# A change to a kernel

A Trainium2 kernel in raw Bass for eight cores. Each change is traced through the code before it is run; then its result is given, and at the end why.

## The inputs

From the reference program:

~~~python
kernel_name = 'mk_seq_preln_d1_jaxref_1024_0ae786'
def setup_inputs(seed: int = 0):
    np.random.seed(seed)
    _w = jnp.asarray
    def _L0_attn_setup():
        import jax, jax.numpy as jnp
        import numpy as np
        DIMS = 1024
        STATE = 2 * DIMS
        EPS = 1e-08
        def _rmsnorm(v, scale):
            d = v.shape[-1]
            n = jnp.sqrt(jnp.sum(v * v, axis=-1, keepdims=True)) * d ** (-0.5)
            return scale * v / (n + EPS)
        key = jax.random.key(seed)
        ks = jax.random.split(key, 5)
        x = jax.random.normal(ks[0], (4, 2048, DIMS), dtype=jnp.float32)
        ls_scale = jnp.ones((DIMS // 2,), dtype=jnp.float32)
        rs_scale = jnp.ones((DIMS // 2,), dtype=jnp.float32)
        split_scale = jnp.full((DIMS,), 0.1, dtype=jnp.float32)
        sk = (1.0 / DIMS) ** 0.5
        Wk = jax.random.uniform(ks[1], (DIMS, STATE), jnp.float32, -sk, sk)
        Wugg = jax.random.uniform(ks[2], (DIMS, 3 * STATE), jnp.float32, -sk, sk)
        so = (1.0 / STATE) ** 0.5
        Wout = jax.random.uniform(ks[3], (STATE, DIMS), jnp.float32, -so, so)
        return {'x': x, 'ls_scale': ls_scale, 'rs_scale': rs_scale, 'split_scale': split_scale, 'Wk': Wk, 'Wugg': Wugg, 'Wout': Wout}
    _L0_attn_in = _L0_attn_setup()
    def _L0_ffn_setup():
        import jax, jax.numpy as jnp
        import numpy as np
        D_MODEL, D_FF, N_EXPERTS, TOP_K = (1024, 4096, 4, 2)
        B, S = (4, 2048)
        key = jax.random.key(seed)
        ks = jax.random.split(key, 7)
        s_r = 1.0 / np.sqrt(D_MODEL)
        s_f = 1.0 / np.sqrt(D_FF)
        return {'x': jax.random.normal(ks[0], (B, S, D_MODEL), dtype=jnp.float32), 'Wr': jax.random.uniform(ks[1], (D_MODEL, N_EXPERTS), jnp.float32, -s_r, s_r), 'br': jnp.zeros((N_EXPERTS,), jnp.float32), 'W1': jax.random.uniform(ks[2], (N_EXPERTS, D_MODEL, D_FF), jnp.float32, -s_r, s_r), 'b1': jax.random.uniform(ks[3], (N_EXPERTS, D_FF), jnp.float32, -s_r, s_r), 'W2': jax.random.uniform(ks[4], (N_EXPERTS, D_FF, D_MODEL), jnp.float32, -s_f, s_f), 'b2': jax.random.uniform(ks[5], (N_EXPERTS, D_MODEL), jnp.float32, -s_f, s_f)}
    _L0_ffn_in = _L0_ffn_setup()
    _d = {
        "L0_attn_x": _L0_attn_in["x"],
        "L0_attn_ls_scale": _L0_attn_in["ls_scale"],
        "L0_attn_rs_scale": _L0_attn_in["rs_scale"],
        "L0_attn_split_scale": _L0_attn_in["split_scale"],
        "L0_attn_Wk": _L0_attn_in["Wk"],
        "L0_attn_Wugg": _L0_attn_in["Wugg"],
        "L0_attn_Wout": _L0_attn_in["Wout"],
        "L0_ffn_Wr": _L0_ffn_in["Wr"],
        "L0_ffn_br": _L0_ffn_in["br"],
        "L0_ffn_W1": _L0_ffn_in["W1"],
        "L0_ffn_b1": _L0_ffn_in["b1"],
        "L0_ffn_W2": _L0_ffn_in["W2"],
        "L0_ffn_b2": _L0_ffn_in["b2"],
    }
    _x0 = _d["L0_attn_x"]
    _d["L0_attn_x"] = jax.random.normal(jax.random.fold_in(jax.random.key(seed), 1), (8, 4096, 1024), dtype=_x0.dtype)
    del _x0
    return _d
~~~

## The kernel

This version passes the check below. Parts that the changes do not touch are left out, as marked.

~~~python
import contextlib
import numpy as np
import concourse.bass as bass
import concourse.mybir as mybir
from concourse.bass_utils import run_bass_kernel_spmd
F32 = mybir.dt.float32
BF16 = mybir.dt.bfloat16
I32 = mybir.dt.int32
AF = mybir.ActivationFunctionType
ALU = mybir.AluOpType
AX = mybir.AxisListType
D = 1024
S = 4096
STN = 2048
DFF = 4096
NE = 4
T = 512
MT = 4
KC = 8
NG = 4
NCH = S // T
NT = S // 128
JF = 32
NFULL = 2 * S // T - NE + 1
NMORE = NE - 1
NB = NFULL + NE + NMORE
CAP = S + T
NSLOT = NE * CAP
PAD = S
R = 13
LN_EPS = 1e-5
RMS_EPS = 1e-8
SEMS = ("l_c l_b1v l_x0 l_x1 l_x2 l_x3 l_x4 l_x5 l_x6 l_x7 l_wa0 l_wa1 l_wa2 l_wa3 l_wx l_wo l_wrb l_tini st_o0 st_o1 st_o2 st_o3 l_om0 l_om1 "
# ... lines 34 to 39 left out
LAG = 5
LATE = 16
FIRST = 3
JPOS = 12
JEXP = 8
def block_order():
    order = [("full", q) for q in range(NFULL - NE)]
    for e in range(NE):
        order += [("end", e), ("full", NFULL - NE + e)]
    return order + [("full", NFULL + q) for q in range(NMORE)]
ORDER = block_order()
NQ = NFULL + NMORE
def entry(b):
    kind, k = ORDER[b]
    return k if kind == "full" else NQ + k
def unit_order():
    units = []
    for g in range(NG):
        if g in (0, NG - 1):
            units += [(g, c, jj) for c in range(NCH) for jj in range(4)]
        else:
            units += [(g, c, jj) for h in range(2) for jj in range(4) for c in range(4 * h, 4 * h + 4)]
    return units
UNITS = unit_order()
NU = len(UNITS)
LAST = {(g, jj): i for i, (g, c, jj) in enumerate(UNITS)}
def tensor_order():
    seq = []
    for i, (g, c, jj) in enumerate(UNITS):
        seq.append(("P", i))
        if g == 0 and c + 1 < NCH:
            seq += [("T", c + 1, f) for f in ((0,), (1,), (2, 3), ())[jj]]
        if i == 30:
            seq.append(("B", 0))
        if g == NG - 1:
            seq += out_order(i - (NU - 32) - LAG)
    for t in range(32 - LAG, NT):
        seq += out_order(t)
    return seq + [("R", NCH - 1)]
def out_order(t):
    if t < 0:
        return []
    return [("O", t)] + ([("R", t // 4 - 1)] if t % 4 == 2 and t >= 4 else [])
def bank_order(seq):
    bank, before, last, n = {}, {}, {}, 0
    for what in seq:
        for w in {"P": range(4), "R": range(1)}.get(what[0], ()):
            key = what + (w,)
            if what[0] == "R":
                b = 5
            else:
                n = (n + 1) % (6 if what[1] < NU - 32 else 5)
                b = n
            bank[key] = b
            before[key] = last.get(b)
            last[b] = key
    return bank, before
SEQ = tensor_order()
BANK, BEFORE = bank_order(SEQ)
class Own:
    def __init__(self, eng, sem):
        self.eng, self.sem, self.n, self.at = eng, sem, {}, None
    def wait(self):
        if self.at is not None:
            self.eng.wait_ge(self.sem[self.at], self.n[self.at])
    def inc(self, instr, name, by=1):
        instr.then_inc(self.sem[name], by)
        self.n[name] = self.n.get(name, 0) + by
        self.at = name
def gate_value(i, w):
    return 3 * i + {0: 1, 2: 2, 3: 3}[w]
def build_program():
    nc = bass.Bass("TRN2", target_bir_lowering=False)
    x_in = nc.dram_tensor("x_in", [S, D], F32, kind="ExternalInput").ap()
    ls_in = nc.dram_tensor("ls_scale", [512], F32, kind="ExternalInput").ap()
    rs_in = nc.dram_tensor("rs_scale", [512], F32, kind="ExternalInput").ap()
    sp_in = nc.dram_tensor("split_scale", [D], F32, kind="ExternalInput").ap()
    wk_in = nc.dram_tensor("Wk", [D, STN], F32, kind="ExternalInput").ap()
    wugg_in = nc.dram_tensor("Wugg", [D, 3 * STN], F32, kind="ExternalInput").ap()
    wout_in = nc.dram_tensor("Wout", [STN, D], F32, kind="ExternalInput").ap()
    wr_in = nc.dram_tensor("Wr", [D, NE], F32, kind="ExternalInput").ap()
    br_in = nc.dram_tensor("br", [NE], F32, kind="ExternalInput").ap()
    w1_in = nc.dram_tensor("W1", [NE, D, DFF], F32, kind="ExternalInput").ap()
    b1_in = nc.dram_tensor("b1", [NE, DFF], F32, kind="ExternalInput").ap()
    w2_in = nc.dram_tensor("W2", [NE, DFF, D], F32, kind="ExternalInput").ap()
    b2_in = nc.dram_tensor("b2", [NE, D], F32, kind="ExternalInput").ap()
    y_out = nc.dram_tensor("y_out", [S, D], F32, kind="ExternalOutput").ap()
    sW1 = nc.dram_tensor("sW1", [NE, 8, 128, KC, 512], BF16, kind="Internal").ap()
    sW2 = nc.dram_tensor("sW2", [NE, 8, 128, 8, 512], BF16, kind="Internal").ap()
    souts = nc.dram_tensor("souts", [NCH, 128, 12, T], BF16, kind="Internal").ap()
    sxn2 = nc.dram_tensor("sxn2", [S, D], BF16, kind="Internal").ap()
    stab = nc.dram_tensor("stab", [NSLOT, 2], I32, kind="Internal").ap()
    x_t = x_in.rearrange("(t p) d -> t p d", p=128)
    y_t = y_out.rearrange("(t p) d -> t p d", p=128)
    xn2_t = sxn2.rearrange("(t p) d -> t p d", p=128)
# ... lines 135 to 139 left out
    with contextlib.ExitStack() as stack:
        E = stack.enter_context
        idb = E(nc.sbuf_tensor("idb", [128, 128], BF16))
        tri = E(nc.sbuf_tensor("tri", [128, 128], BF16))
        ones = E(nc.sbuf_tensor("ones", [128, 128], BF16))
        sc_sb = E(nc.sbuf_tensor("sc_sb", [128, KC], F32))
        cst = E(nc.sbuf_tensor("cst", [128, 2], F32))
        brb = E(nc.sbuf_tensor("brb", [128, NE], F32))
        iuv = E(nc.sbuf_tensor("iuv", [128, NE, NE], I32))
        eoff = E(nc.sbuf_tensor("eoff", [128, 16], F32))
        ids = E(nc.sbuf_tensor("ids", [128, NT], I32))
        hcar = E(nc.sbuf_tensor("hcar", [128, 16], F32))
        bnb = E(nc.sbuf_tensor("bnb", [128, MT, 2, 6], F32))
        mv = E(nc.sbuf_tensor("mv", [128, MT, 2, 2], F32))
        st4 = E(nc.sbuf_tensor("st4", [128, 2, MT], F32))
        tt = E(nc.sbuf_tensor("tt", [128, 12], F32))
        ln = E(nc.sbuf_tensor("ln", [128, 12], F32))
        sq = E(nc.sbuf_tensor("sq", [128, 12], F32))
        g8 = E(nc.sbuf_tensor("g8", [128, MT, 2], F32))
        m1 = E(nc.sbuf_tensor("m1", [128, NT], F32))
        aa = E(nc.sbuf_tensor("aa", [128, NT], F32))
        bb = E(nc.sbuf_tensor("bb", [128, NT], F32))
        nm8 = E(nc.sbuf_tensor("nm8", [128, MT, 2], F32))
        sm = E(nc.sbuf_tensor("sm", [128, NT, 2], F32))
        m2n = E(nc.sbuf_tensor("m2n", [128, NT], F32))
        ssq = E(nc.sbuf_tensor("ssq", [128, NT], F32))
        brd = E(nc.sbuf_tensor("brd", [128, NE], F32))
        lnv2 = E(nc.sbuf_tensor("lnv2", [128, NT], F32))
        r2 = E(nc.sbuf_tensor("r2", [128, NT], F32))
        nb2 = E(nc.sbuf_tensor("nb2", [128, NT], F32))
        lraw = E(nc.sbuf_tensor("lraw", [128, NT, NE], F32))
        lg = E(nc.sbuf_tensor("lg", [128, MT, NE], F32))
        mx = E(nc.sbuf_tensor("mx", [128, MT], F32))
        ex = E(nc.sbuf_tensor("ex", [128, MT, NE], F32))
        gt = E(nc.sbuf_tensor("gt", [128, 2, MT, NE, NE], F32))
        lu = E(nc.sbuf_tensor("lu", [128, 2, NE, NE], F32))
        win = E(nc.sbuf_tensor("win", [128, MT, NE], F32))
        fs = E(nc.sbuf_tensor("fs", [128, 2, MT, NE], F32))
        mkb = E(nc.sbuf_tensor("mkb", [128, MT, NE], BF16))
        cm = E(nc.sbuf_tensor("cm", [128, NE], F32))
        cms = E(nc.sbuf_tensor("cms", [128, NE], F32))
        cmf = E(nc.sbuf_tensor("cmf", [128, NE], BF16))
        wn = E(nc.sbuf_tensor("wn", [128, MT, NE], F32))
        s2 = E(nc.sbuf_tensor("s2", [128, MT], F32))
        slot = E(nc.sbuf_tensor("slot", [128, MT, NE], F32))
        sel = E(nc.sbuf_tensor("sel", [128, 2, MT, NE], F32))
        tabr = E(nc.sbuf_tensor("tabr", [128, 2, 2, MT, 2], I32))
        sidx = E(nc.sbuf_tensor("sidx", [128, 2, 2, MT], I32))
        cmb = E(nc.sbuf_tensor("cmb", [128, NE], BF16))
        cnt = E(nc.sbuf_tensor("cnt", [128, NE], F32))
        p4 = E(nc.sbuf_tensor("p4", [128, MT], F32))
        few = E(nc.sbuf_tensor("few", [128, NE], F32))
        fe = E(nc.sbuf_tensor("fe", [128, 2], F32))
        oh = E(nc.sbuf_tensor("oh", [128, NE], F32))
        kt = E(nc.sbuf_tensor("kt", [128, NE, 8], F32))
        ktg = E(nc.sbuf_tensor("ktg", [128, NE, 8], F32))
        kb = E(nc.sbuf_tensor("kb", [128, NE], F32))
        cb = E(nc.sbuf_tensor("cb", [128, NE], F32))
        bio = E(nc.sbuf_tensor("bio", [128, NQ], F32))
        sch = E(nc.sbuf_tensor("sch", [128, 4, NB], F32))
        pcol = E(nc.sbuf_tensor("pcol", [128, 1], F32))
        schi = E(nc.sbuf_tensor("schi", [128, NQ], I32))
        rem = E(nc.sbuf_tensor("rem", [128, MT, NE], F32))
        dcnt = E(nc.sbuf_tensor("dcnt", [128, NE], F32))
        rti = E(nc.sbuf_tensor("rti", [128, NE + NMORE], I32))
        tix = E(nc.sbuf_tensor("tix", [128, NB, MT], I32))
        b1s = E(nc.sbuf_tensor("b1s", [128, 128], F32))
        b1c = E(nc.sbuf_tensor("b1c", [128, 2, JF], F32))
        tabc = E(nc.sbuf_tensor("tabc", [128, NB, MT, 2], I32))
        phase_a = contextlib.ExitStack()
        A = phase_a.enter_context
        xnT = A(nc.sbuf_tensor("xnT", [128, NCH, KC, T], BF16))
        wa = A(nc.sbuf_tensor("wa", [128, 4, KC, 4, 128], BF16))
        ktile = A(nc.sbuf_tensor("ktile", [128, 2, T + 1], F32))
        ut = A(nc.sbuf_tensor("ut", [128, 2, T], F32))
        hneg = A(nc.sbuf_tensor("hneg", [128, 2, T], F32))
        gob = A(nc.sbuf_tensor("gob", [128, 2, T], BF16))
        ost = A(nc.sbuf_tensor("ost", [128, 4, T], BF16))
        early = contextlib.ExitStack()
        xl = early.enter_context(nc.sbuf_tensor("xl", [128, 8, D], F32))
        xn1 = early.enter_context(nc.sbuf_tensor("xn1", [128, 8, D], BF16))
        idf = early.enter_context(nc.sbuf_tensor("idf", [128, 128], F32))
        b1v = early.enter_context(nc.sbuf_tensor("b1v", [128, 128], F32))
        iii = early.enter_context(nc.sbuf_tensor("iii", [128, 128], I32))
        tini = early.enter_context(nc.sbuf_tensor("tini", [128, NSLOT // 128, 2], I32))
        lsrs = early.enter_context(nc.sbuf_tensor("lsrs", [128, 2, KC], F32))
        early.close()
        late = contextlib.ExitStack()
        wout = late.enter_context(nc.sbuf_tensor("wout", [128, 16, D], BF16))
        wrd = late.enter_context(nc.sbuf_tensor("wrd", [128, NE - 1, D], F32))
        xr = late.enter_context(nc.sbuf_tensor("xr", [128, MT, D], F32))
        om0 = late.enter_context(nc.sbuf_tensor("om0", [128, 16, T], BF16))
        hi = late.enter_context(nc.sbuf_tensor("hi", [128, 2, D], BF16))
        junk = late.enter_context(nc.sbuf_tensor("junk", [128, D], BF16))
        junk2 = late.enter_context(nc.sbuf_tensor("junk2", [128, D], BF16))
        late.close()
        phase_a.close()
        acc = E(nc.sbuf_tensor("acc", [128, MT, D], F32))
        xg = E(nc.sbuf_tensor("xg", [128, MT, D], BF16))
        xT = E(nc.sbuf_tensor("xT", [128, KC, T], BF16))
        ring_x = E(nc.sbuf_tensor("ring_x", [128, 4, 4096], BF16))
        ring_a = E(nc.sbuf_tensor("ring_a", [128, 4, 4096], BF16))
        b2b = E(nc.sbuf_tensor("b2b", [128, 2, D], F32))
        ring_s = E(nc.sbuf_tensor("ring_s", [128, 5136], BF16))
        h1 = E(nc.sbuf_tensor("h1", [128, JF, T], BF16))
        ring_w = E(nc.sbuf_tensor("ring_w", [128, 6144], BF16))
        yg = E(nc.sbuf_tensor("yg", [128, MT, D], F32))
        ring_o = E(nc.sbuf_tensor("ring_o", [128, 2, 4096], BF16))
        ring_j = E(nc.sbuf_tensor("ring_j", [128, 4096], BF16))
        ring = ([ring_x[:, i, :] for i in range(4)] + [ring_a[:, i, :] for i in range(4)]
                + [ring_s[:, 0:4096], ring_o[:, 0, :], ring_o[:, 1, :], ring_w[:, 0:4096], ring_j[:]])
        pb = [E(nc.psum_tensor(f"pb{i}", [128, 512], F32)) for i in range(8)]
        pbb = [pb[i][:].bitcast(BF16) for i in range(8)]
        sem = {n: E(nc.semaphore(n)) for n in SEMS}
        om1 = xnT[:, 0:2].rearrange("p c k t -> p (c k) t")
        wax = om0[:].rearrange("p k t -> p (k t)").rearrange("p (s k w c) -> p s k w c", s=2, w=4, c=128)
        def om(c, k):
            return om0[:, k, :] if c % 2 == 0 else om1[:, (k + 4) % 16, :]
        def weights(g, c, jj):
            if g == 1 and jj < 2:
                return wax[:, jj]
            if (g, c, jj) == (NG - 1, 0, 3):
                return wax[:, 0]
            return wa[:, jj]
        wrraw = xr[:].rearrange("p m d -> p (m d)").rearrange("p (d e) -> p d e", e=NE)
        def conv(gp, k):
            e, i = k // 16, k % 16
            if i < 8:
                gp.dma_start(out=sW1[e, i], in_=w1_p[e][:, :, i * 512:(i + 1) * 512]).then_inc(sem[f"cv{e}"], 16)
            else:
                h, g = (i - 8) // 4, (i - 8) % 4
                gp.dma_start(out=sW2[e, i - 8], in_=w2_p[e, h, g]).then_inc(sem[f"cv{e}"], 16)
        def sync_program(sp):
            def load_x(t):
                if t >= 8:
                    sp.wait_ge(sem["a_x1"], t - 7)
                    if t < 12:
                        sp.wait_ge(sem["v_x1"], t - 7)
                sp.dma_start(out=xl[:, t % 8, :], in_=x_t[t]).then_inc(sem[f"l_x{t % 8}"], 16)
# ... lines 279 to 295 left out
            def load_wr():
                sp.wait_ge(sem["a_x1"], NT)
                sp.wait_ge(sem["p_t1"], 4 * NCH)
                sp.wait_ge(sem["l_tini"], 16)
                sp.wait_ge(sem["p_b1"], 1)
                sp.dma_start(out=xr[:].rearrange("p m d -> p (m d)"),
                             in_=wr_in.rearrange("d e -> (d e)")[None, :].broadcast_to([128, D * NE])
                             ).then_inc(sem["l_wrb"], 16)
            def store_outs(i):
                g, c, jj = UNITS[i]
                sp.wait_ge(sem["v_o"], i + 1)
                sp.dma_start(out=souts[c][:, 4 * g + jj, :], in_=ost[:, i % 4, :]).then_inc(sem[f"st_o{i % 4}"], 16)
            def load_om(c):
                if c == 0:
                    sp.wait_ge(sem["p_a"], 4 * (NU - 28))
                elif c == 1:
                    sp.wait_ge(sem["p_a"], 4 * (NU - 24))
                else:
                    sp.wait_ge(sem["p_o"], 4 * (c - 1))
                for k in range(4):
                    sp.wait_ge(sem[f"st_o{k}"], 16 * (NU - 32) // 4)
                for k in (0, 4, 8):
                    sp.dma_start(out=om0[:, k:k + 4, :] if c % 2 == 0 else om1[:, k + 4:k + 8, :],
                                 in_=souts[c][:, k:k + 4, :]).then_inc(sem[f"l_om{c % 2}"], 16)
            for i, (g, c, jj) in enumerate(UNITS):
# ... lines 321 to 326 left out
                if g < NG - 1:
                    store_outs(i)
            for c in range(NCH):
                load_om(c)
            sp.wait_ge(sem["v_first"], 1)
            sp.wait_ge(sem["a_b1"], 1)
            sp.wait_ge(sem["v_o"], NU)
            def load_biases(b, e):
                sp.dma_start(out=b1c[:, b % 2, :], in_=b1s[:, e * JF:(e + 1) * JF]).then_inc(sem["l_b1"], 16)
                sp.dma_start(out=b2b[:, b % 2, :],
                             in_=b2_in[e][None, :].broadcast_to([128, D])).then_inc(sem["l_b2"], 16)
            def load_piece(b, i, e):
                n = 16 * b + i
                if n >= R:
                    wait_piece_used(sp, n - R)
                elif n < 8:
                    sp.wait_ge(sem["p_a"], 4 * NU)
                elif n == 9:
                    sp.wait_ge(sem["p_o"], 4 * (NCH - 1))
                elif n == 11:
                    sp.wait_ge(sem["v_dot"], NT)
                elif n == 12:
                    sp.wait_ge(sem["a_hi"], NT)
                    for k in range(2):
                        sp.wait_ge(sem[f"st_h{k}"], 16 * NT // 2)
                src = sW1[e, i] if i < 8 else sW2[e, i - 8]
                sp.dma_start(out=ring[n % R], in_=src.rearrange("p k c -> p (k c)")
# ... lines 354 to 367 left out
            def expert_weights(b, e):
                sp.wait_ge(sem[f"cv{e}"], 16 * 16)
                load_biases(b, e)
                for i in range(16):
                    load_piece(b, i, e)
            each_block(sp, block_weights)
        def each_block(eng, body):
            body(0)
            eng.wait_ge(sem["v_sched"], 1)
            used = [eng.alloc_register(f"{eng.engine.name}_used{k}") for k in range(NMORE)]
            for k in range(NMORE):
                eng.reg_load(used[k], rti[0:1, NE + k:NE + k + 1])
            for b in range(1, NB - NMORE):
                body(b)
            more_blocks(eng, body, used)
        def more_blocks(eng, body, used):
            b = NB - len(used)
            with eng.If_ne(used[0], 0):
                body(b)
                if len(used) > 1:
                    more_blocks(eng, body, used[1:])
        def wait_piece_used(eng, n):
            b, i = n // 16, n % 16
            if i < 8:
                eng.wait_ge(sem["p_1"], JF * b + 4 * i + 4)
            else:
                h, g = (i - 8) // 4, (i - 8) % 4
                if g < 3:
                    eng.wait_ge(sem["p_2p"], 6 * b + 3 * h + g + 1)
                else:
                    eng.wait_ge(sem["p_2"], 8 * b + 4 * h + 4)
        def gpsimd_program(gp):
# ... lines 400 to 415 left out
            def load_wa(g, jj, to, s):
                j = 4 * g + jj
                col = slice(j * 128, (j + 1) * 128)
                gp.dma_start(out=to[:, :, 0, :], in_=wugg_p[:, :, 1, col]).then_inc(s, 16)
                gp.dma_start(out=to[:, :, 1, :], in_=wugg_p[:, :, 0, col]).then_inc(s, 16)
                gp.dma_start(out=to[:, :, 2, :], in_=wk_p[:, :, col]).then_inc(s, 16)
                gp.dma_start(out=to[:, :, 3, :], in_=wugg_p[:, :, 2, col]).then_inc(s, 16)
            def load_group(g, jj):
                load_wa(g, jj, weights(g, 1, jj), sem[f"l_wa{jj}"])
            def scatter_table(c):
                gp.wait_ge(sem["v_tab"], c + 1)
                if c == 0:
                    gp.wait_ge(sem["l_tini"], 16)
                for k in range(2):
                    for m in range(MT):
                        gp.indirect_dma_start(
                            out=stab, out_offset=bass.IndirectOffsetOnAxis(ap=sidx[:, c % 2, k, m:m + 1], axis=0),
                            in_=tabr[:, c % 2, k, m, :], in_offset=None,
                            bounds_check=slot_end, oob_is_err=False).then_inc(sem[f"st_t{c % 2}"], 16)
# ... lines 435 to 439 left out
            for i, (g, c, jj) in enumerate(UNITS):
# ... lines 441 to 452 left out
                if i in (52, 60, 68, 76):
# ... lines 454 to 456 left out
                    gp.dma_start(out=wout[:, 4 * k:4 * k + 4, :],
                                 in_=wout_p[:, 4 * k:4 * k + 4, :]).then_inc(sem["l_wo"], 16)
                if i >= 2 and i % 2 == 0 and n_conv < 64 - LATE:
                    gp.wait_ge(sem["p_a"], 4 * (i + 1))
                    conv(gp, n_conv)
                    n_conv += 1
            def load_xr(t):
                if t == 0:
                    gp.wait_ge(sem["v_wr"], 1)
                if t >= 4:
                    gp.wait_ge(sem[f"st_y{t % 4}"], 16 * (t // 4))
                    gp.wait_ge(sem["v_dot"], t - 3)
                    gp.wait_ge(sem["a_hi"], t - 3)
                gp.dma_start(out=xr[:, t % 4, :], in_=x_t[t]).then_inc(sem[f"l_xr{t % 4}"], 16)
            def store_y(t):
                gp.wait_ge(sem["v_add"], t + 1)
                gp.dma_start(out=y_t[t], in_=xr[:, t % 4, :]).then_inc(sem[f"st_y{t % 4}"], 16)
            def store_hi(t):
                gp.wait_ge(sem["a_hi"], t + 1)
                gp.dma_start(out=xn2_t[t], in_=hi[:, t % 2, :]).then_inc(sem[f"st_h{t % 2}"], 16)
            def gather_tab(b):
                if b == 0:
                    gp.wait_ge(sem["v_first"], 1)
                    for i in range(2):
                        gp.wait_ge(sem[f"st_t{i}"], 16 * 8 * (FIRST + 1) // 2)
                if b == 1:
                    gp.wait_ge(sem["v_sched"], 1)
                    for i in range(2):
                        gp.wait_ge(sem[f"st_t{i}"], 16 * 8 * NCH // 2)
                for m in range(MT):
                    gp.indirect_dma_start(
                        out=tabc[:, b, m, :], out_offset=None, in_=stab,
                        in_offset=bass.IndirectOffsetOnAxis(ap=tix[:, entry(b), m:m + 1], axis=0),
                        bounds_check=slot_end, oob_is_err=False).then_inc(sem[f"l_id{b % 2}"], 16)
            def gather_x(b):
                if b == 0:
                    gp.wait_ge(sem["p_a"], 4 * (NU - 32 + 4 * 3))
                    for i in range(2):
                        gp.wait_ge(sem[f"st_h{i}"], 16 * 2 * (FIRST + 1))
                else:
                    gp.wait_ge(sem["p_x"], 4 * b)
                if b == 1:
                    for i in range(2):
                        gp.wait_ge(sem[f"st_h{i}"], 16 * NT // 2)
                gp.wait_ge(sem[f"l_id{b % 2}"], 64 * (b // 2 + 1))
                rows, end = (sxn2, row_end) if b > 0 else (sxn2[0:T * (FIRST + 1)], first_end)
                for m in range(MT):
                    gp.indirect_dma_start(
                        out=xg[:, m, :], out_offset=None, in_=rows,
                        in_offset=bass.IndirectOffsetOnAxis(ap=tabc[:, b, m, 0:1], axis=0),
                        bounds_check=end, oob_is_err=False).then_inc(sem["l_xg"], 16)
            for t in range(3):
                load_xr(t)
            for t in range(NT):
                if t >= 1:
                    store_hi(t - 1)
                if t + 3 < NT:
                    load_xr(t + 3)
                store_y(t)
                if t % 4 == 3 and t >= 4:
                    scatter_table(t // 4 - 1)
                if t == 4 * (FIRST + 2) + 4:
                    gather_tab(0)
                if t == 4 * (FIRST + 2) + 5:
                    gather_x(0)
            store_hi(NT - 1)
            def gather_y(b):
                for m in range(MT):
                    gp.indirect_dma_start(
                        out=yg[:, m, :], out_offset=None, in_=y_out,
                        in_offset=bass.IndirectOffsetOnAxis(ap=tabc[:, b, m, 0:1], axis=0),
                        bounds_check=row_end, oob_is_err=False).then_inc(sem["l_yg"], 16)
            def scatter_y(b):
                kind, k = ORDER[b]
                if kind == "end":
                    gp.wait_ge(sem["v_y"], MT * (k + 1))
                else:
                    gp.wait_ge(sem["v_ev"], 8 * b + 8)
                for m in range(MT):
                    gp.indirect_dma_start(
                        out=y_out, out_offset=bass.IndirectOffsetOnAxis(ap=tabc[:, b, m, 0:1], axis=0),
                        in_=acc[:, m, :], in_offset=None,
                        bounds_check=row_end, oob_is_err=False).then_inc(sem["st_sc"], 16)
                gp.wait_ge(sem["st_sc"], 64 * (b + 1))
            for i in range(4):
                gp.wait_ge(sem[f"st_y{i}"], 16 * NT // 4)
            gp.wait_ge(sem["v_dot"], NT)
            gather_y(0)
            scatter_table(NCH - 1)
            gather_tab(1)
            gather_x(1)
            def block_rows(b):
                if b >= 1:
                    gather_y(b)
                if b + 2 < NB:
                    gather_tab(b + 2)
                if b < LATE // 4:
                    for k in range(4):
                        conv(gp, 64 - LATE + 4 * b + k)
                if b + 2 < NB:
                    gather_x(b + 2)
                scatter_y(b)
                gp.wait_ge(sem["l_xg"], 64 * min(b + 3, NB))
            each_block(gp, block_rows)
        def vector_program(dv):
            own = Own(dv, sem)
            def op(instr, name="v_own"):
                own.inc(instr, name)
                own.wait()
# ... lines 566 to 579 left out
            def set_scales():
                dv.wait_ge(sem["l_c"], 64)
                op(dv.tensor_sub(brd[:], brb[:], brb[:, 0:1].broadcast_to([128, NE])))
                op(dv.tensor_mul(sc_sb[:], lsrs[:, 0, :], lsrs[:, 1, :]), "v_set")
            def apply1_right(m):
                op(dv.tensor_scalar(xn1[:, m, 512:1024], xl[:, m, 512:1024], g8[:, m, 1:2], nm8[:, m, 1:2],
                                    ALU.mult, ALU.add), "v_x1")
            def evict_x1_odd(f):
                dv.wait_ge(sem["p_t1"], f + 1)
                for k in range(2):
                    kc = 2 * f + k
                    op(dv.tensor_scalar(xnT[:, 0, kc, :], pbb[6 + f % 2][:, k * 512:(k + 1) * 512],
                                        sc_sb[:, kc:kc + 1], None, ALU.mult), "v_f")
            def ln1_stats(c, m):
                t = 4 * c + m
                dv.wait_ge(sem[f"l_x{t % 8}"], 16 * (t // 8 + 1))
                for h in range(2):
                    op(dv.bn_stats(bnb[:, m, h, :], xl[:, t % 8, h * 512:(h + 1) * 512]))
                for h in range(2):
                    op(dv.bn_aggr(mv[:, m, h, :], bnb[:, m, h, :]))
            def ln1_var(c):
                q = slice(4 * c, 4 * c + 4)
                t8 = tt[:, 0:8].rearrange("p (m h) -> p m h", h=2)
                if c >= 1:
                    dv.wait_ge(sem["a_r1"], c)
                op(dv.tensor_add(st4[:, 0, :], mv[:, :, 0, 0], mv[:, :, 1, 0]))
                op(dv.tensor_single_scalar(m1[:, q], st4[:, 0, :], 0.5, ALU.mult))
                op(dv.tensor_sub(st4[:, 1, :], mv[:, :, 0, 0], m1[:, q]))
                op(dv.tensor_mul(st4[:, 1, :], st4[:, 1, :], st4[:, 1, :]))
                for h in range(2):
                    op(dv.tensor_add(t8[:, :, h], mv[:, :, h, 1], st4[:, 1, :]))
                op(dv.tensor_add(tt[:, 8:12], t8[:, :, 0], t8[:, :, 1]), "v_st")
# ... lines 612 to 629 left out
            def scan(i):
                g, c, jj = UNITS[i]
                b = i % 2
                dv.wait_ge(sem["p_a"], 4 * i + 2)
                dv.wait_ge(sem["a_g"], gate_value(i, 0))
                op(dv.tensor_mul(ut[:, b, :], pb[BANK["P", i, 1]][:, 0:512], ut[:, b, :]), "v_u")
                dv.wait_ge(sem["a_g"], gate_value(i, 2))
                op(dv.scalar_tensor_tensor(ut[:, b, :], ktile[:, b, 1:T + 1], 1.0, ut[:, b, :],
                                           ALU.subtract, ALU.mult))
                h0 = hcar[:, 0:1] if c == 0 else hcar[:, 1 + jj:2 + jj]
                op(dv.tensor_tensor_scan(hneg[:, b, :], ktile[:, b, 0:T], ut[:, b, :], h0, ALU.mult, ALU.add))
                op(dv.tensor_mul(hcar[:, 1 + jj:2 + jj], hneg[:, b, T - 1:T], ktile[:, b, T:T + 1]))
                dv.wait_ge(sem["a_g"], gate_value(i, 3))
                to = ost[:, i % 4, :]
                if g == NG - 1:
                    to = om(c, 12 + jj)
                    if jj == 0:
                        if c >= 2:
                            dv.wait_ge(sem["p_o"], 4 * (c - 1))
                        else:
                            dv.wait_ge(sem["p_a"], 4 * (NU - 32 + 4 * c))
                elif i >= 4:
                    dv.wait_ge(sem[f"st_o{i % 4}"], 16 * (i // 4))
                op(dv.scalar_tensor_tensor(to, hneg[:, b, :], -1.0, gob[:, b, :], ALU.mult, ALU.mult),
                   "v_o")
            def router_weights():
                dv.wait_ge(sem["l_wrb"], 16)
                for e in range(1, NE):
                    op(dv.tensor_sub(wrd[:, e - 1, :], wrraw[:, :, e], wrraw[:, :, 0]),
                       "v_wr" if e == NE - 1 else "v_own")
            def ln2_sums(t):
                m = t % 4
                dv.wait_ge(sem["a_base"], t + 1)
                dv.wait_ge(sem["p_o"], t + 1)
                for h in range(2):
                    op(dv.scalar_tensor_tensor(xr[:, m, h * 512:(h + 1) * 512], pb[6 + h][:, 0:512], 1.0,
                                               xr[:, m, h * 512:(h + 1) * 512], ALU.mult, ALU.add,
                                               accum_out=sm[:, t, h:h + 1]), "v_add" if h == 1 else "v_own")
                op(dv.tensor_scalar(m2n[:, t:t + 1], sm[:, t, 0:1], sm[:, t, 1:2], -1.0 / D, ALU.add, ALU.mult),
                   "v_m2")
            def ln2_dots(t):
                for e in range(1, NE):
                    op(dv.scalar_tensor_tensor(junk[:], xr[:, t % 4, :], m2n[:, t:t + 1], wrd[:, e - 1, :],
                                               ALU.add, ALU.mult, accum_out=lraw[:, t, e:e + 1]),
                       "v_dot" if e == NE - 1 else "v_own")
# ... lines 675 to 717 left out
            def first_block(bank):
                op(dv.tensor_single_scalar(few[:], bank[:, 16:20], float(T), ALU.is_lt))
                op(dv.scalar_tensor_tensor(fe[:, 0:1], few[:, 1:2], 1.0, few[:, 0:1], ALU.add, ALU.mult))
                op(dv.tensor_copy(schi[:, 0:1], fe[:, 0:1]))
                op(dv.tensor_single_scalar(fe[:, 1:2], fe[:, 0:1], float(CAP), ALU.mult))
                op(dv.tensor_scalar(tix[:, 0, :], p4[:], fe[:, 1:2], None, ALU.add), "v_first")
                op(dv.tensor_scalar(oh[:], bio[:, 1:1 + NE], fe[:, 0:1], None, ALU.is_equal))
# ... lines 725 to 727 left out
                op(dv.tensor_copy(cnt[:], pb[BANK["R", NCH - 1, 0]][:, 16:20]), "v_n")
# ... lines 729 to 772 left out
            def out_rows(t):
                ln2_sums(t)
                ln2_dots(t)
                if t >= 4 and t % 4 == 0:
                    route_masks(t // 4 - 1)
                if t >= 4 and t % 4 == 3:
                    route_rows(t // 4 - 1)
# ... lines 780 to 791 left out
            def evict_x(b):
                base = 4 - 4 * (b % 2) if b > 0 else 0
                for f in range(4):
                    dv.wait_ge(sem["p_x"], 4 * b + f + 1)
                    op(dv.tensor_copy(xT[:, 2 * f:2 * f + 2, :],
                                      pbb[base + f][:, 0:1024].rearrange("p (k t) -> p k t", k=2)), "v_xT")
            for t in range(NT - LAG, NT):
                out_rows(t)
                if t == NT - 4:
                    dv.wait_ge(sem["p_a"], 4 * NU)
                    evict_x(0)
            route_masks(NCH - 1)
# ... lines 804 to 816 left out
                    dv.wait_ge(sem["l_yg"], 64 * (b + 1))
# ... lines 818 to 830 left out
                    dv.wait_ge(sem["l_yg"], 64 * (b + 1))
# ... lines 832 to 834 left out
        def scalar_program(ac):
            own = Own(ac, sem)
            def op(instr, name="a_own", by=1):
                own.inc(instr, name, by)
                own.wait()
            def ln1_roots(c):
                ac.wait_ge(sem["v_st"], c + 1)
                if c >= 1:
                    ac.wait_ge(sem["v_g8"], c)
                op(ac.activation(ln[:, 0:8], tt[:, 0:8], AF.Ln))
                op(ac.activation(ln[:, 8:12], tt[:, 8:12], AF.Ln, scale=0.5, bias=cst[:, 0:1]))
                op(ac.activation(sq[:, 0:8], ln[:, 0:8], AF.Exp, scale=0.5))
                op(ac.activation(sq[:, 8:12], ln[:, 8:12], AF.Exp, scale=-0.5), "a_r1")
            def evict_x1(c, f):
                ac.wait_ge(sem["p_t1"], 4 * c + f + 1)
                ac.wait_ge(sem["v_set"], 10)
                for k in range(2):
                    kc = 2 * f + k
                    op(ac.activation(xnT[:, c, kc, :], pbb[6 + f % 2][:, k * 512:(k + 1) * 512],
                                     AF.Copy, scale=sc_sb[:, kc:kc + 1]), "a_f", 1 if c > 0 else 2)
            def apply1(c, m):
                ac.wait_ge(sem["v_g8"], c + 1)
                if c >= 2:
                    ac.wait_ge(sem["p_t1"], 4 * (c - 1))
                t = 4 * c + m
                for h in range(2 if c > 0 else 1):
                    op(ac.activation(xn1[:, t % 8, h * 512:(h + 1) * 512], xl[:, t % 8, h * 512:(h + 1) * 512],
                                     AF.Identity, bias=nm8[:, m, h:h + 1], scale=g8[:, m, h:h + 1]),
                       "a_x1" if h == 1 or c == 0 else "a_own")
            def gates(i):
                b = i % 2
                if i == 0:
                    ac.wait_ge(sem["v_set"], 9)
                if i >= 2:
                    ac.wait_ge(sem["v_o"], i - 1)
                for w in (0, 2, 3):
                    ac.wait_ge(sem["p_a"], 4 * i + w + 1)
                    dst = {0: ut[:, b, :], 2: ktile[:, b, 1:T + 1], 3: gob[:, b, :]}[w]
                    op(ac.activation(dst, pb[BANK["P", i, w]][:, 0:512], AF.Sigmoid), "a_g")
            def residual(t):
                ac.wait_ge(sem[f"l_xr{t % 4}"], 16 * (t // 4 + 1))
                op(ac.activation(xr[:, t % 4, :], xr[:, t % 4, :], AF.Identity,
                                 bias=bb[:, t:t + 1], scale=aa[:, t:t + 1]), "a_base")
            def norm2(t):
                ac.wait_ge(sem["v_m2"], t + 1)
                op(ac.activation(junk2[:], xr[:, t % 4, :], AF.Square, bias=m2n[:, t:t + 1],
                                 accum_out=ssq[:, t:t + 1]))
                op(ac.activation(lnv2[:, t:t + 1], ssq[:, t:t + 1], AF.Ln, scale=1.0 / D, bias=cst[:, 0:1]))
                op(ac.activation(r2[:, t:t + 1], lnv2[:, t:t + 1], AF.Exp, scale=-0.5), "a_r2")
                op(ac.activation(nb2[:, t:t + 1], m2n[:, t:t + 1], AF.Copy, scale=r2[:, t:t + 1]))
                if t >= 2:
                    ac.wait_ge(sem[f"st_h{t % 2}"], 16 * (t // 2))
                op(ac.activation(hi[:, t % 2, :], xr[:, t % 4, :], AF.Identity,
                                 bias=nb2[:, t:t + 1], scale=r2[:, t:t + 1]), "a_hi")
            def exps(c):
                ac.wait_ge(sem["v_mx"], c + 1)
                op(ac.activation(ex[:], ex[:], AF.Exp), "a_ex")
            for c in range(2):
# ... lines 893 to 898 left out
            def out_rows(t):
                if t + 1 < NT:
                    residual(t + 1)
                if t >= 1:
                    norm2(t - 1)
                if t >= 4 and t % 4 == 1:
                    exps(t // 4 - 1)
# ... lines 906 to 926 left out
            def block_gelus(b):
                base = 4 * (b % 2)
                ac.wait_ge(sem["l_b1"], 16 * (b + 1))
                if b == 0:
                    ac.wait_ge(sem["p_o"], NT)
                for j in range(JF):
                    if b == 0 and j == JEXP:
                        exps(NCH - 1)
                    ac.wait_ge(sem["p_1"], JF * b + j + 1)
                    ac.activation(h1[:, j, :], pb[base + j % 4][:, 0:512], AF.Gelu,
                                  bias=b1c[:, b % 2, j:j + 1]).then_inc(sem["a_ge"], 1)
            each_block(ac, block_gelus)
        def tensor_program(pe):
# ... lines 940 to 956 left out
            def wait_bank(*use):
                was = BEFORE[use]
                if was is None:
                    return
                if was[0] == "R":
                    pe.wait_ge(sem["v_tab"], was[1] + 1)
                elif was[2] == 1:
                    pe.wait_ge(sem["v_u"], was[1] + 1)
                else:
                    pe.wait_ge(sem["a_g"], gate_value(was[1], was[2]))
            def projections(i):
                g, c, jj = UNITS[i]
# ... lines 969 to 975 left out
                for w in range(4):
                    wait_bank("P", i, w)
                    for kc in range(KC):
                        mm = pe.matmul(pb[BANK["P", i, w]][:, 0:512], lhsT=weights(g, c, jj)[:, kc, w, :], rhs=xnT[:, c, kc, :],
                                       start=(kc == 0), stop=(kc == KC - 1))
                    mm.then_inc(sem["p_a"], 1)
            def out_projection(t):
                c, m = t // MT, t % MT
                if m == 0:
                    pe.wait_ge(sem[f"l_om{c % 2}"], 48 * (c // 2 + 1))
                    pe.wait_ge(sem["v_o"], NU - 32 + 4 * (c + 1))
                if t == 0:
                    pe.wait_ge(sem["a_b1"], 1)
                    pe.wait_ge(sem["l_wo"], 64)
                if t >= 1:
                    pe.wait_ge(sem["v_add"], t)
                for k in range(16):
                    for h in range(2):
                        i = pe.matmul(pb[6 + h][:, 0:512], lhsT=om(c, k)[:, m * 128:(m + 1) * 128],
                                      rhs=wout[:, k, h * 512:(h + 1) * 512], start=(k == 0), stop=(k == 15))
                i.then_inc(sem["p_o"], 1)
            def positions(c):
                bank = pb[BANK["R", c, 0]]
                wait_bank("R", c, 0)
                pe.wait_ge(sem["v_mk"], c + 1)
                pe.matmul(bank[:, 0:16], lhsT=tri[:], rhs=mkb[:].rearrange("p m e -> p (m e)"), start=True, stop=False)
                for m in range(MT - 1):
                    pe.matmul(bank[:, NE * (m + 1):16], lhsT=ones[:],
                              rhs=mkb[:, m:m + 1, :].broadcast_to([128, MT - 1 - m, NE]), start=False, stop=False)
                i = pe.matmul(bank[:, 0:16], lhsT=ones[:], rhs=cmb[:].unsqueeze(1).broadcast_to([128, MT, NE]),
                              start=False, stop=True)
                if c == FIRST + 1:
                    i = pe.matmul(bank[:, 16:20], lhsT=ones[:], rhs=cmb[:], start=True, stop=True)
                if c == NCH - 1:
                    i = pe.matmul(bank[:, 16:20], lhsT=ones[:], rhs=cmf[:], start=True, stop=True)
                i.then_inc(sem["p_pos"], 1)
            def transposes2(b):
                base = 4 - 4 * (b % 2) if b > 0 else 0
                if b == 0:
                    pe.wait_ge(sem["a_g"], 3 * NU)
                    pe.wait_ge(sem["v_u"], NU)
                pe.wait_ge(sem["l_xg"], 64 * (b + 1))
                for f in range(4):
# ... lines 1019 to 1027 left out
            for what in SEQ:
# ... lines 1029 to 1036 left out
                elif what[0] == "B":
                    pe.wait_ge(sem["l_b1v"], 16)
                    pe.wait_ge(sem["a_f"], 8 * NCH)
                    pe.transpose(pb[6][:, 0:128], b1v[:], idf[:]).then_inc(sem["p_b1"], 1)
                elif what[1] < NCH - 1:
                    positions(what[1])
            def landed(n):
                pe.wait_ge(sem[f"l_r{n % R}"], 16 * (n // R + 1))
            def expert_block(b, r):
                base = 4 * (b % 2)
                oth = 4 - base
                for j in range(JF):
# ... lines 1049 to 1055 left out
                    for kc in range(KC):
                        col = kc * 512 + (j % 4) * 128
                        i = pe.matmul(pb[base + j % 4][:, 0:r * 128], lhsT=ring[n % R][:, col:col + 128],
                                      rhs=xT[:, kc, 0:r * 128], start=(kc == 0), stop=(kc == KC - 1))
                    i.then_inc(sem["p_1"], 1)
                if b == 0:
                    pe.wait_ge(sem["v_add"], NT)
                    pe.wait_ge(sem["v_tab"], NCH)
                    pe.wait_ge(sem["v_sched"], 1)
                if b >= 1:
# ... lines 1066 to 1094 left out
            def block_tiles(b):
                kind, k = ORDER[b]
                if b >= 1:
                    pe.wait_ge(sem["v_ev"], 8 * (b - 1) + 4)
                pe.wait_ge(sem["v_xT"], 4 * (b + 1))
                if b == 1:
                    for e in range(NE):
                        pe.reg_load(ends[e], rti[0:1, e:e + 1])
                if kind == "full":
                    expert_block(b, MT)
                else:
                    end_block(b, ends[k])
# ... lines 1107 to 1128 left out
_CACHE = {}
def _get_program():
    if "nc" not in _CACHE:
        _CACHE["nc"] = build_program()
    return _CACHE["nc"]
def kernel(L0_attn_x, L0_attn_ls_scale, L0_attn_rs_scale, L0_attn_split_scale,
# ... lines 1135 to 1137 left out
    B = x.shape[0]
# ... lines 1139 to 1157 left out
~~~

## The check

Each version is built for the chip and then run in the instruction-level simulator with its race detector on. The run must end, and the outputs must be finite and agree with the reference within bounds. A version can fail by a data race, a semaphore race, a deadlock, NaN or inf, wrong values, a read of memory that it has not written, or a refusal by the build. The simulator fills memory that was never written with NaN and refuses most reads of bytes that still belong to an earlier tile.

## Change 1, to the kernel above

~~~diff
--- before.py
+++ after.py
@@ -75,18 +75,20 @@
             seq += out_order(i - (NU - 32) - LAG)
     for t in range(32 - LAG, NT):
         seq += out_order(t)
-    return seq + [("R", NCH - 1)]
+    return seq + [("R", NCH - 2), ("R", NCH - 1)]
 def out_order(t):
     if t < 0:
         return []
-    return [("O", t)] + ([("R", t // 4 - 1)] if t % 4 == 2 and t >= 4 else [])
+    return [("O", t)] + ([("R", t // 4 - 1)] if t % 4 == 2 and 4 <= t < NT - 2 else [])
+def out_bank(t):
+    return 4 if t in (NT - 3, NT - 1) else 6
 def bank_order(seq):
     bank, before, last, n = {}, {}, {}, 0
     for what in seq:
         for w in {"P": range(4), "R": range(1)}.get(what[0], ()):
             key = what + (w,)
             if what[0] == "R":
-                b = 5
+                b = 6 if what[1] == NCH - 2 else 5
             else:
                 n = (n + 1) % (6 if what[1] < NU - 32 else 5)
                 b = n
@@ -339,13 +341,15 @@
                 n = 16 * b + i
                 if n >= R:
                     wait_piece_used(sp, n - R)
-                elif n < 8:
+                elif n < 2:
                     sp.wait_ge(sem["p_a"], 4 * NU)
-                elif n == 9:
-                    sp.wait_ge(sem["p_o"], 4 * (NCH - 1))
-                elif n == 11:
+                elif n < 7:
+                    sp.wait_ge(sem["p_o"], NT - 6 + n)
+                else:
+                    sp.wait_ge(sem["p_1"], 4 * (n - 6))
+                if n == 11:
                     sp.wait_ge(sem["v_dot"], NT)
-                elif n == 12:
+                if n == 12:
                     sp.wait_ge(sem["a_hi"], NT)
                     for k in range(2):
                         sp.wait_ge(sem[f"st_h{k}"], 16 * NT // 2)
@@ -468,12 +472,6 @@
                     gp.wait_ge(sem["v_dot"], t - 3)
                     gp.wait_ge(sem["a_hi"], t - 3)
                 gp.dma_start(out=xr[:, t % 4, :], in_=x_t[t]).then_inc(sem[f"l_xr{t % 4}"], 16)
-            def store_y(t):
-                gp.wait_ge(sem["v_add"], t + 1)
-                gp.dma_start(out=y_t[t], in_=xr[:, t % 4, :]).then_inc(sem[f"st_y{t % 4}"], 16)
-            def store_hi(t):
-                gp.wait_ge(sem["a_hi"], t + 1)
-                gp.dma_start(out=xn2_t[t], in_=hi[:, t % 2, :]).then_inc(sem[f"st_h{t % 2}"], 16)
             def gather_tab(b):
                 if b == 0:
                     gp.wait_ge(sem["v_first"], 1)
@@ -508,18 +506,15 @@
             for t in range(3):
                 load_xr(t)
             for t in range(NT):
-                if t >= 1:
-                    store_hi(t - 1)
                 if t + 3 < NT:
                     load_xr(t + 3)
-                store_y(t)
-                if t % 4 == 3 and t >= 4:
-                    scatter_table(t // 4 - 1)
-                if t == 4 * (FIRST + 2) + 4:
+                if t == 4 * (FIRST + 3):
                     gather_tab(0)
-                if t == 4 * (FIRST + 2) + 5:
+                if t % 4 == 0 and t >= 8:
+                    scatter_table(t // 4 - 2)
+                if t == 4 * (FIRST + 3) + 1:
                     gather_x(0)
-            store_hi(NT - 1)
+            scatter_table(NCH - 2)
             def gather_y(b):
                 for m in range(MT):
                     gp.indirect_dma_start(
@@ -662,7 +657,7 @@
                 dv.wait_ge(sem["a_base"], t + 1)
                 dv.wait_ge(sem["p_o"], t + 1)
                 for h in range(2):
-                    op(dv.scalar_tensor_tensor(xr[:, m, h * 512:(h + 1) * 512], pb[6 + h][:, 0:512], 1.0,
+                    op(dv.scalar_tensor_tensor(xr[:, m, h * 512:(h + 1) * 512], pb[out_bank(t) + h][:, 0:512], 1.0,
                                                xr[:, m, h * 512:(h + 1) * 512], ALU.mult, ALU.add,
                                                accum_out=sm[:, t, h:h + 1]), "v_add" if h == 1 else "v_own")
                 op(dv.tensor_scalar(m2n[:, t:t + 1], sm[:, t, 0:1], sm[:, t, 1:2], -1.0 / D, ALU.add, ALU.mult),
@@ -877,6 +872,7 @@
                                  bias=bb[:, t:t + 1], scale=aa[:, t:t + 1]), "a_base")
             def norm2(t):
                 ac.wait_ge(sem["v_m2"], t + 1)
+                ac.dma_start(out=y_t[t], in_=xr[:, t % 4, :]).then_inc(sem[f"st_y{t % 4}"], 16)
                 op(ac.activation(junk2[:], xr[:, t % 4, :], AF.Square, bias=m2n[:, t:t + 1],
                                  accum_out=ssq[:, t:t + 1]))
                 op(ac.activation(lnv2[:, t:t + 1], ssq[:, t:t + 1], AF.Ln, scale=1.0 / D, bias=cst[:, 0:1]))
@@ -886,6 +882,7 @@
                     ac.wait_ge(sem[f"st_h{t % 2}"], 16 * (t // 2))
                 op(ac.activation(hi[:, t % 2, :], xr[:, t % 4, :], AF.Identity,
                                  bias=nb2[:, t:t + 1], scale=r2[:, t:t + 1]), "a_hi")
+                ac.dma_start(out=xn2_t[t], in_=hi[:, t % 2, :]).then_inc(sem[f"st_h{t % 2}"], 16)
             def exps(c):
                 ac.wait_ge(sem["v_mx"], c + 1)
                 op(ac.activation(ex[:], ex[:], AF.Exp), "a_ex")
@@ -987,16 +984,24 @@
                 if t == 0:
                     pe.wait_ge(sem["a_b1"], 1)
                     pe.wait_ge(sem["l_wo"], 64)
-                if t >= 1:
+                if t == NT - 3:
+                    pe.wait_ge(sem["a_g"], 3 * NU)
+                    pe.wait_ge(sem["v_u"], NU)
+                    pe.wait_ge(sem["v_tab"], NCH - 2)
+                elif t >= NT - 2:
+                    pe.wait_ge(sem["v_add"], t - 1)
+                elif t >= 1:
                     pe.wait_ge(sem["v_add"], t)
                 for k in range(16):
                     for h in range(2):
-                        i = pe.matmul(pb[6 + h][:, 0:512], lhsT=om(c, k)[:, m * 128:(m + 1) * 128],
+                        i = pe.matmul(pb[out_bank(t) + h][:, 0:512], lhsT=om(c, k)[:, m * 128:(m + 1) * 128],
                                       rhs=wout[:, k, h * 512:(h + 1) * 512], start=(k == 0), stop=(k == 15))
                 i.then_inc(sem["p_o"], 1)
             def positions(c):
                 bank = pb[BANK["R", c, 0]]
                 wait_bank("R", c, 0)
+                if c >= NCH - 2:
+                    pe.wait_ge(sem["v_add"], NT - (NCH - 1 - c))
                 pe.wait_ge(sem["v_mk"], c + 1)
                 pe.matmul(bank[:, 0:16], lhsT=tri[:], rhs=mkb[:].rearrange("p m e -> p (m e)"), start=True, stop=False)
                 for m in range(MT - 1):
~~~

### Trace

1. Hunks in order.
- `tensor_order`, `out_order`: R6 moves to the tail of SEQ. `out_bank` sends tiles 29 and 31 to banks 4/5. `bank_order` puts R6 in bank 6.
- `load_piece`: pieces 2 to 6 wait on `p_o`, 7 to 12 on `p_1`; the waits for n = 11 and 12 become additions.
- gpsimd: `store_y` and `store_hi` go, with their `v_add` and `a_hi` waits; `scatter_table` and `gather_tab(0)` move.
- `ln2_sums`, `out_projection`: bank from `out_bank(t)`, new waits on PE.
- ACT `norm2`: issues both stores, on `st_y*` and `st_h*`.
- `positions`: `v_add` wait for c = 6 and 7.

2. SEQ. `t % 4 == 2 and 4 <= t < 30` gives t = 6, 10, ..., 26, so R0 to R5; the tail adds R6 and R7. Every R appears once. P cycles through banks 0 to 5, so bank 6 has no predecessor in `bank_order` and `BEFORE["R",6,0]` is None. R7 in bank 5 follows R5, hence `v_tab >= 6`. Projections never use bank 6, so the table itself is sound. The real predecessors in banks 6 and 5 are O tiles, which the table does not track; step 3 checks those.

3. Are the banks free at the tail?
- O29 writes 4/5 after `a_g >= 3*NU`, `v_u >= NU`, `v_tab >= 6`: all projection evictions and R5's reads are done.
- O30 writes 6/7 after `v_add >= 29`, which is tile 28 read.
- O31 writes 4/5 after `v_add >= 30`, tile 29 read.
- R6 writes bank 6 after `v_add >= 31`, tile 30 read.
- R7 writes bank 5 after `v_add >= 32`, tile 31 read.

Block 0's first products use banks 0 to 3, and its other half is behind `v_add >= NT` and `v_tab >= NCH`. The PSUM rule of the Trainium skill is that two engines must not be in one bank and quadrant at once; these counts keep them apart. The rows where `route_rows` reads the R bank are left out.

4. Can the tail lock up? DVE at t = 28 does `ln2_sums(28)`, then `evict_x(0)`, which needs `p_x`; the call of `transposes2(0)` is left out. O29 needs `v_tab >= 6`, made at DVE t = 27 by `route_rows(5)`, whose R5 follows O26. O31 needs `v_add >= 30`, after `evict_x(0)`. In the old order O30 already needed `v_add >= 30`, so the transposes had to stand before O30, and they still precede O31. R6 needs `v_add` 31 and `v_mk` 7 (`route_masks(6)`, t = 28); `route_rows(6)` at DVE t = 31 then has its input after R6. No cycle shows.

5. Pieces on sync. n = 0, 1 wait `p_a >= 4*NU`; n = 2 to 6 wait `p_o >= 28, 29, 30, 31, 32`; n = 7 waits `p_1 >= 4`, n = 9 `p_1 >= 12`, n = 12 `p_1 >= 24`. Output j of block 0 uses piece j // 4, so 24 outputs need pieces 0 to 5, all issued earlier in the queue. Piece 9 covers `om0`, last read by tiles 24 to 27; the queue passed `p_o >= 32` at n = 6. Pieces 11 and 12 keep `v_dot` and `a_hi`/`st_h`. For n >= 13 the first branch holds as before. The new gates only come later than the old ones.

6. ACT's stores. `norm2(t)` waits `v_m2 >= t + 1`, and DVE issues that operation after its own wait on `v_add`, so `xr` is final when the y store goes out. The hi store follows `op(...)`, whose `own.wait()` waits for `a_hi` itself, so the activation has completed. Slot reuse: `hi` waits `st_h{t%2} >= 16*(t//2)`, and `load_xr(t)` waits `st_y{t%4} >= 16*(t//4)`. Per semaphore only one store is in flight, so the Trainium skill's warning about two DMAs sharing a count does not bite.

7. Does gpsimd still advance? Loop t issues `load_xr(t+3)`, needing the y store of tile t-1 and `a_hi >= t`. ACT reaches `norm2(t-1)` after `residual(t+1)`, whose load was issued in loop t-2. No cycle. `scatter_table` runs at t = 8, 12, 16, 20 (c = 0 to 3); at t = 24 `gather_tab(0)` waits 256 on each `st_t`, met by exactly those four. Then c = 4 at 24, c = 5 at 28, c = 6 after the loop, c = 7 after `gather_y(0)`.

8. Which later gpsimd accesses leaned on the removed waits? First `gather_x(0)`: `xg` lies 16 KiB into the phase-A region, that is on `xnT` chunk 2, and it keeps `p_a >= 4*(NU-32+12)`, all readers of chunk 2. It also keeps its `st_h` counts of 128, which are tiles 0 to 15. That one holds.

9. Next `gather_y(0)`. Where is `yg`? Sizes per partition from the phase-A start: acc 16384, xg 8192, xT 8192, ring_x 32768, ring_a 32768, b2b 8192, ring_s 10272, h1 32768, ring_w 12288, so `yg` begins at 161824. Phase A: xnT 65536, wa 32768, ktile 4104, ut 4096, hneg 4096, gob 2048, ost 4096 come to 116744; wout 32768 and wrd 12288 put `xr` at 161800, or 161824 if the start is rounded to 32. Both are 16384 bytes. So `yg[:, 3]` lies on `xr[:, 3]` whichever holds.

10. Who reads `xr[:, 3]` last? ACT in `norm2(31)`: after the y store is issued, `AF.Square` reads `xr[:, 3, :]`, then Ln, Exp, Copy, then the Identity activation into `hi` reads it again and increments `a_hi` to 32. Formerly gpsimd ran `store_hi(NT - 1)`, waiting `a_hi >= 32`, before `gather_y(0)`. Now its waits there are `v_tab >= 7` (`scatter_table(6)`), `st_y0..3 >= 128` and `v_dot >= 32`.

11. Does any of these imply `a_hi >= 32`? `st_y3 >= 128` means tile 31's y store landed; it was issued before the Square, so it proves only that ACT finished `norm2(30)`. `v_dot >= 32` is DVE's `ln2_dots(31)`, which follows `ln2_sums(31)`, whose printed waits are `a_base >= 32` and `p_o`; `residual(31)` precedes even `norm2(29)`. `v_tab >= 7` comes from `route_rows(6)`, about tiles 24 to 27; its waits are partly left out, but it precedes `route_masks(7)` on DVE, which would be the step needing tile 31's statistics. The earlier `load_xr(31)` asked only `a_hi >= 28`. The sync queue does wait `a_hi >= NT` at n = 12, but gpsimd does not wait on sync there.

12. So the indirect gather into `yg[:, 3]` (a DMA write) has no order against ACT's two reads of `xr[:, 3]` in `norm2(31)`. The skill's big-picture page states that engines run independently with only semaphores between them. Finite data would sit in the bytes either way; the race itself is what the detector reports.

13. Weighing: banks, piece gates, stores and scatter order close on printed counts. The one opening is the lost `a_hi >= NT` before `gather_y(0)`. It does not depend on the schedule, since no chain orders the pair; only a hidden wait in `route_rows` on tile 31 could close it, and that is unlikely for chunk 6. The forecast is a data race in SBUF between the gather into `yg` and ACT's last reads of `xr`.

Verdict before the run: it fails with a data race (chance of passing: 9 in 100).

### Result

The version failed with a data race.

~~~text
RaceCondition: Single-core race (core 0)
WRITE(yg) without proper synchronization with prior op READ(xr) which is Activation instruction #799, but this WRITE is only synchronized with Activation instructions through #792. The current op is SDMA packets on SWDGE queue 0 (qPoolDynamic) engines 0,1,2,3,4,5,6,7,8,9,10,11,12,13,14,15 (#219 on engine 0).
Prior Instruction I-10685 : ACT Activation out=[dt.bfloat16@hi_set+1024:[[2048, 128], [1, 1024]]] in=[dt.float32@xr_set+3072:[[4096, 128], [1, 1024]], dt.float32@nb2_set+31:[[32, 128], [1, 1]], dt.float32@r2_set+31:[[32, 128], [1, 1]], 0] func=ActivationFunctionType.Identity  update:S[a_hi]++1
Current Instruction I-3463 :  PL DMACopy out=[dt.float32@yg_set+3072:[[4096, 128], [1, 1024]]] in=[dt.float32@y_out_set:[[1024, 4096], [1, 1024]], dt.int32@tabc_set+6:[[160, 128], [1, 1]], R[Pool_val_4095_3055]] queue=qPoolDynamic mode=Copy oob_is_err=False cce_op=AluOpType.bypass single_packet=False ant_dge_precooked=False  update:S[l_yg]+=16
~~~

## Trying a fix

Step 12 found this fault. The prior READ is the Identity activation of `norm2(31)` on `xr_set+3072`; the WRITE is `gather_y(0)` into `yg_set+3072`, synchronized only through Activation #792 instead of #799. The repair restores the lost `a_hi >= NT` wait before that gather.

~~~diff
--- before.py
+++ after.py
@@ -537,4 +537,5 @@
                 gp.wait_ge(sem[f"st_y{i}"], 16 * NT // 4)
             gp.wait_ge(sem["v_dot"], NT)
+            gp.wait_ge(sem["a_hi"], NT)
             gather_y(0)
             scatter_table(NCH - 1)
~~~

The Identity activation of tile 31 raises `a_hi` to 32 on completion, and the Square before it has already been waited for by ACT, so both reads of `xr[:, 3]` precede the gather. No count changes. The wait stands after `scatter_table(NCH - 2)`, and the last `load_xr` is long issued, so ACT needs nothing from behind it. The remaining risk is a second fault in left-out routing lines or in the moved table scatters. Chance of passing: 86 in 100.

The patched version passed the check.

The pass confirms that no race remained behind the gather in the simulator; the patched version was not run on a chip. The patch cures the fault. It holds all four gathers of `gather_y(0)`, and what follows them on Pool, until `norm2(31)` has read `xr`, as the first kernel did. The wait could also stand directly before the loop over `st_y{i}`. The change's hunks were tested only together, so none is proven alone.

## Why change 1 failed

The deciding rule is that engines run independently and order only through semaphores; it comes from the Trainium skill's architecture page. Before the change, `store_hi(NT - 1)` made Pool wait for `a_hi` at 32 ahead of `gather_y(0)`, and that protected these reads. The store moved to ACT and the wait went with it. A chip could be harmed too (not run): an early gather could put other rows into `hi`, hence into `sxn2`.

The trace in hindsight. The forecast was right, and by the true cause. Steps 9 to 11 decided it, and they hold: both sums recount to 161824 and 161800 bytes, the latter 161824 when rounded to 32, and the waits left on Pool do not cover `norm2(31)`. Step 11 leaned on left-out lines of `route_rows` and step 4 on the unseen call of `transposes2`. The first run settles the first doubt: no hidden wait ordered the pair. The patched version's pass, with one added wait, settles for the simulator the bank, piece-gate and deadlock doubts of steps 3, 4, 5 and 7.

To carry over. When a store moves from one queue to another, list the waits that leave the old queue with it, and check each later access there to the memory that they protected, also under another name. A store's completion covers only reads that were ordered before it, not reads of the same buffer that follow its issue.
